# A change to a kernel

A Trainium2 kernel in raw Bass. Each change is traced through the code before it is run; then its result is given, and at the end why.

## The inputs

From the reference program:

~~~python
kernel_name = 'mk_flamingo_gated_d2_seqx_r8_d25e2c'
~~~

The reference program's inputs, by name, type and shape:

~~~text
x: float32 [8, 128, 256]
ctx_2048: float32 [8, 128, 256]
g_xattn: float32 [2]
g_ffn: float32 [2]
L0_xattn_ssm_kernel: float32 [16, 256]
L0_xattn_D: float32 [16]
L0_ffn_w_gate: float32 [256, 64]
L0_ffn_w_shared_up: float32 [256, 128]
L0_ffn_w_shared_down: float32 [64, 256]
L0_ffn_w_up: float32 [64, 256, 64]
L0_ffn_w_down: float32 [64, 32, 256]
L1_xattn_time_decay: float32 [256]
L1_xattn_time_first: float32 [256]
L1_ffn_gate_weight: float32 [8, 256]
L1_ffn_w_gate: float32 [8, 176, 256]
L1_ffn_w_up: float32 [8, 176, 256]
L1_ffn_w_down: float32 [8, 256, 176]
L1_ffn_w_shared_gate: float32 [352, 256]
L1_ffn_w_shared_up: float32 [352, 256]
L1_ffn_w_shared_down: float32 [256, 352]
~~~

## The kernel

This version passes the check below. Parts that the changes do not touch are left out, as marked.

~~~python
from contextlib import ExitStack
import concourse.bass as bass
from concourse import mybir
F32 = mybir.dt.float32
F32R = mybir.dt.float32r
BF16 = mybir.dt.bfloat16
U32 = mybir.dt.uint32
I32 = mybir.dt.int32
ALU = mybir.AluOpType
ACT = mybir.ActivationFunctionType
AX = mybir.AxisListType
P = 128
B, R, C = 8, 128, 256
NT = C // P
HEADS, HD = 16, 8
HG = 4
NHG = HEADS // HG
HB = B // 2
KW = HD * HD
BLK = NT * HG
LN_EPS = 1e-5
KT = 3
CP = KT * P
# ... lines 24 to 26 left out
WD0 = [min(CE0, ES0 - a) * H0 for a in range(0, ES0, CE0)]
CH0 = len(WD0)
UW0 = 2 * sum(WD0)
NK0 = sum(-(-w // P) for w in WD0)
E1, H1, TOP1, HS1 = 8, 176, 2, 352
ES1 = E1 + HS1 // H1
CF1 = CP // ES1
WD1 = [ES1 * min(CF1, H1 - a) for a in range(0, H1, CF1)]
CH1 = len(WD1)
UW1 = 2 * sum(WD1)
NK1 = sum(-(-w // P) for w in WD1)
Q1 = CH0 * B
L0 = 4
W0 = NT * UW0 + NK0 * C
NP0 = 16
PC0 = W0 // NP0
NPZ, NPL = 1, 6
GR1 = 4
NU1 = GR1 * B
PCU1 = NT * UW1 // NU1
ND1 = NK1
DPR = 3 * KT
D1_OVER = -(-DPR * C // (2 * CP))
DP0 = ND1 - KT - 2
DOWNS0 = [list(range(a, b)) for a, b in ((0, 0), (0, 0), (0, 3), (3, 5), (5, 7), (7, DP0))]
Z0_POOL = (0, 1, 2, 3)
LAG = 3
Q_END = Q1 + CH1 * B
DOWNS1 = [list(range(DP0 + a, DP0 + b)) for a, b in ((0, 1), (1, 3), (3, ND1 - DP0), (0, 0), (0, 0))]
PIECES0 = (1, 2, 4, 5)
SPLITS0 = (0, 1, 3, 4)
RT0, RT1 = 11, 11
EK, EV, WK = 4, 2, 8
Y0 = 4
S_GATE, S_TD, S_FS = 0, 4, 4 + NT
S_WG0 = S_FS + NT
S_WG1 = S_WG0 + NT * E0
SMALL = S_WG1 + NT * E1
def build(nc, small_d, x, ctx_t, ctx_rev, conv_pad, w0, w1, taps_d, out):
    es = ExitStack()
    with es:
        def sb(name, shape, dt=F32, stack=es):
            return stack.enter_context(nc.sbuf_tensor(name, shape, dt))
        def pb(name, shape):
            return es.enter_context(nc.psum_tensor(name, shape, F32))
        def sem(name):
            return es.enter_context(nc.semaphore(name))
# ... lines 74 to 79 left out
        xs = sb("xs", [P, B, C])
# ... lines 81 to 84 left out
        w0_lo = sb("w0_lo", [P, W0], F32R)
# ... lines 86 to 96 left out
        bst = sb("bst", [P, 6])
        mv = sb("mv", [P, 2])
        ve = sb("ve", [P, 1])
# ... lines 100 to 108 left out
        tz = sb("tz", [P, 2, HG, 2 * P], stack=a_stage)
        z = sb("z", [P, NT, HG, B * KW], stack=a_stage)
        qt = sb("qt", [P, NT, B, R], stack=a_stage)
        prod = sb("prod", [P, 4, B * KW], stack=a_stage)
        oc = sb("oc", [P, NT, B, R], stack=a_stage)
# ... lines 114 to 156 left out
        U = [pb(f"U{i}", [P, 2, 512]) for i in range(2)]
        HT = [pb(f"HT{i}", [P, 512]) for i in range(2)]
        DN = pb("DN", [P, 512])
        M0 = pb("M0", [P, 512])
        Y = [U[0][:, 0, :], U[0][:, 1, :], U[1][:, 0, :], U[1][:, 1, :]]
        M = [M0, HT[0], HT[1], DN] + Y
        TURN, LG, PS = M0[:, 0:C], M0[:, C:C + E0], M0[:, C + E0:C + 2 * E0]
        g1 = g[:, :, E0 - E1:E0 - E1 + ES1]
        LG1 = M0[:, C:C + E1]
        def up0(low, t, a, b):
            return (w0_hi, w0_lo)[low][:, t * UW0 + a:t * UW0 + b]
        def up1(low, t, a, b):
            return (w1u_hi, w1u_lo)[low][:, t * UW1 + a:t * UW1 + b]
        def down0(low, k):
            return (w0_hi, w0_lo)[low][:, NT * UW0 + k * C:NT * UW0 + (k + 1) * C]
        def down1_at(k):
            return (k // DPR) * UW0 + (k % DPR) * C
        def down1(low, k):
            return (w0_hi, w0_lo)[low][:, down1_at(k):down1_at(k) + C]
        ctx_in = [sem(f"ctx_in{i}") for i in range(NT)]
        x_in = [sem(f"x_in{i}") for i in range(2)]
        small_in, ct_in, out_done = sem("small_in"), sem("ct_in"), sem("out_done")
        toep0_in, toep_in = sem("toep0_in"), sem("toep_in")
        w0_in = [sem(f"w0_in{i}") for i in range(L0)]
        w1_in = [sem(f"w1_in{i}") for i in range(L0)]
        down1_in = [sem(f"down1_in{j}") for j in range(CH1)]
        pad_in, with_d, taps_out = sem("pad_in"), sem("with_d"), sem("taps_out")
        memset_ok, const_ok, iota_ok = sem("memset_ok"), sem("const_ok"), sem("iota_ok")
        passed_dve, passed_pool = sem("passed_dve"), sem("passed_pool")
        setup_dve, setup_act = sem("setup_dve"), sem("setup_act")
        s0_hi, s0_lo = sem("s0_hi"), sem("s0_lo")
        s1_hi, s1_lo = sem("s1_hi"), sem("s1_lo")
        qstep, qvar_ok, qrstd_ok, qn_ok = sem("qstep"), sem("qvar_ok"), sem("qrstd_ok"), sem("qn_ok")
        qT_ps, qT_ok = sem("qT_ps"), sem("qT_ok")
        z_dve, z_pool, z0_pool = sem("z_dve"), sem("z_pool"), sem("z0_pool")
        conv_ps, oc_ok = sem("conv_ps"), sem("oc_ok")
        prod_ok = sem("prod_ok")
        oT_ps, x1_ok = sem("oT_ps"), sem("x1_ok")
        ln_step, var_ok, rstd_ok, xn_ok = sem("ln_step"), sem("var_ok"), sem("rstd_ok"), sem("xn_ok")
        xT_ps, xT_ok, xT_hi_ok, xT_lo_ok = sem("xT_ps"), sem("xT_ok"), sem("xT_hi_ok"), sem("xT_lo_ok")
        lg_ps, nmx_ok, exp_ok, route, mask_ok = sem("lg_ps"), sem("nmx_ok"), sem("exp_ok"), sem("route"), sem("mask_ok")
        pos_ps, g_ok, run_ok = sem("pos_ps"), sem("g_ok"), sem("run_ok")
        up_ps, sil_ok, av_ok, hw_ok = sem("up_ps"), sem("sil_ok"), sem("av_ok"), sem("hw_ok")
        hT_ps, hT_hi_ok, hT_lo_ok, down_ps = sem("hT_ps"), sem("hT_hi_ok"), sem("hT_lo_ok"), sem("down_ps")
        x2_ok, x4_ok, pad_ok, hpad_ok = sem("x2_ok"), sem("x4_ok"), sem("pad_ok"), sem("hpad_ok")
        ln2_step, var2_ok, rstd2_ok, xn2_ok = sem("ln2_step"), sem("var2_ok"), sem("rstd2_ok"), sem("xn2_ok")
        kT_ps, ek_ok, ev_ok, wk = sem("kT_ps"), sem("ek_ok"), sem("ev_ok"), sem("wk")
        y_ok, yT_ps, x3_ok = sem("y_ok"), sem("yT_ps"), sem("x3_ok")
        block = es.enter_context(nc.Block())
        def tiles(width):
            return -(-width // P)
        def width0(j, last=False):
            return WD0[j] if j < CH0 else (WD1 if last else WD0)[j - CH0]
        def width1(j):
            return WD1[j % CH1]
        def pieces0(columns):
            return -(-columns // PC0)
        def z_dve_count(hg, h):
            own = [i for i in range(HG) if i not in Z0_POOL]
            return HG + len(own) * (hg - 1) + own.index(h) + 1 if hg else h + 1
        def dyn(t, b):
            if isinstance(b, int):
                return t[:, b]
            return t[:, bass.ds(b, 1)].rearrange("p o c -> p (o c)")
        def ctx_of(b):
            if isinstance(b, int):
                return ct[:, :, b, :]
            return ct[:, :, bass.ds(b, 1), :].rearrange("p t o r -> p t (o r)")
        @block.sync
        def _(sp):
            def toeplitz(hg, signal):
                src = bass.AP(taps_d.tensor, hg * (HG * 3 * P), [[1, P], [3 * P, HG], [1, 2 * P]])
                sp.dma_start(tz[:, hg % 2], src).then_inc(signal, 16)
            sp.dma_start(padded[:], conv_pad).then_inc(pad_in, 16)
            sp.dma_start(cr[:, 0], ctx_rev[:, 0]).then_inc(ctx_in[0], 16)
            sp.wait_ge(with_d, 1)
            sp.dma_start(taps_d, padded[:, 0:3 * P]).then_inc(taps_out, 16)
            for i in range(2):
                half = slice(i * HB, (i + 1) * HB)
                sp.dma_start(xs[:, half], x[half].rearrange("b r c -> r b c")).then_inc(x_in[i], 16)
            sp.wait_ge(taps_out, 16)
            toeplitz(0, toep0_in)
            sp.dma_start(small[:], small_d).then_inc(small_in, 16)
            sp.dma_start(cr[:, 1], ctx_rev[:, 1]).then_inc(ctx_in[1], 16)
            toeplitz(1, toep_in)
            for i in range(L0):
                part = slice(i * W0 // L0, (i + 1) * W0 // L0)
                sp.dma_start(w0_raw[:, part], w0[:, part]).then_inc(w0_in[i], 16)
            for hg in range(2, NHG):
                sp.wait_ge(toep_in, 16 * (hg - 1))
                sp.wait_ge(conv_ps, BLK * (hg - 1))
                toeplitz(hg, toep_in)
            sp.wait_ge(x1_ok, B)
            for i in range(L0):
                part = slice(i * NT * UW1 // L0, (i + 1) * NT * UW1 // L0)
                sp.dma_start(w1_raw[:, part], w1[:, part]).then_inc(w1_in[i], 16)
                if i == 0:
                    sp.dma_start(ct[:], ctx_t).then_inc(ct_in, 16)
            sp.wait_ge(up_ps, CH0 * (B - 1) + D1_OVER)
            for j in range(CH1):
                at, src, n = down1_at(KT * j), NT * UW1 + KT * j * C, tiles(WD1[j]) * C
                sp.dma_start(w0_raw[:, at:at + n], w1[:, src:src + n])\
                    .then_inc(down1_in[j], 16)
            with sp.Fori(0, B) as b:
                sp.wait_ge(x4_ok, b + 1)
                sp.dma_start(out[bass.ds(b, 1)].rearrange("b r c -> r (b c)"), dyn(xs, b)).then_inc(out_done, 16)
            sp.wait_ge(out_done, 16 * B)
        @block.gpsimd
        def _(pool):
# ... lines 266 to 275 left out
            pool.wait_ge(const_ok, 4)
            def z_of(t, hg, h, signal):
                rows = cr[:, t, :, bass.ds(hg * (HG * HD) + h * HD, HD)]
                pool.tensor_tensor(z[:, t, h, :].rearrange("p (b i j) -> p b i j", b=B, i=HD),
                                   rows.unsqueeze(3).to_broadcast([P, B, HD, HD]),
                                   rows.unsqueeze(2).to_broadcast([P, B, HD, HD]), ALU.mult).then_inc(signal, 1)
            def low0(m):
                pool.wait_ge(s0_hi, m + 1)
                at = bass.ds(m * PC0, PC0)
                pool.tensor_tensor(w0_lo[:, at], w0_raw[:, at], w0_hi[:, at].bitcast(F32),
                                   ALU.subtract).then_inc(s0_lo, 1)
            for i in range(2):
                half = slice(i * HB, (i + 1) * HB)
                pool.wait_ge(qvar_ok, i + 1)
                pool.tensor_tensor(rsq[:, half], veq[:, half], nhalf[:, half], ALU.pow).then_inc(qrstd_ok, 1)
            pool.wait_ge(ctx_in[1], 16)
            for h in range(HG):
                z_of(1, 0, h, z_pool)
            pool.wait_ge(ctx_in[0], 16)
            with pool.Fori(0, NHG - 1) as hg:
                for h in range(HG):
                    pool.wait_ge(conv_ps, BLK * hg + NT * (h + 1))
                    z_of(1, hg + 1, h, z_pool)
                    if h in Z0_POOL:
                        z_of(0, hg + 1, h, z0_pool)
                    if h < NPZ:
                        low0(NPZ * hg + h)
            for m in range(NPZ * (NHG - 1), NP0 - NPL):
                low0(m)
            def rstd(n):
                pool.wait_ge(var_ok, n + 1)
                pool.tensor_tensor(rs[:], ve[:], nhalf[:, 0:1], ALU.pow).then_inc(rstd_ok, 1)
            def rstd2(b):
                pool.wait_ge(var2_ok, b + 1)
                pool.tensor_tensor(rs2[:], ve2[:], nhalf[:, 0:1], ALU.pow).then_inc(rstd2_ok, 1)
            def xT_low(n, par):
                pool.wait_ge(xT_hi_ok, n + 1)
                pool.tensor_tensor(xT_lo[:, par], xT[:], xT_hi[:, par].bitcast(F32), ALU.subtract)\
                    .then_inc(xT_lo_ok, 1)
            def weigh(q, par, weights, experts, width):
                pool.wait_ge(av_ok, q + 1)
                if not (isinstance(q, int) and q < 2):
                    pool.wait_ge(hT_ps, q - 1)
                pool.tensor_tensor(hw[:, par, 0:width].rearrange("p (e h) -> p e h", e=experts),
                                   av[:, 0:width].rearrange("p (e h) -> p e h", e=experts),
                                   weights.unsqueeze(2).to_broadcast([P, experts, width // experts]), ALU.mult)\
                    .then_inc(hw_ok, 1)
            def weigh0(q, c, par):
                experts = WD0[c] // H0
                weigh(q, c % 2, g[:, par, c * CE0:c * CE0 + experts], experts, WD0[c])
            def weigh1(q, c, par):
                weigh(q, (CH1 * par + c) % 2, g1[:, par, :], ES1, WD1[c])
            def low_up1(m):
                pool.wait_ge(s1_hi, m + 1)
                at = bass.ds(m * PCU1, PCU1)
                pool.tensor_tensor(w1u_lo[:, at], w1_raw[:, at], w1u_hi[:, at].bitcast(F32),
                                   ALU.subtract).then_inc(s1_lo, 1)
            def with_values(b):
                pool.wait_ge(ct_in, 16)
                pool.wait_ge(ek_ok, EK * b + EK)
                pool.tensor_tensor(ev[:], ek[:], ctx_of(b), ALU.mult).then_inc(ev_ok, 1)
                pool.tensor_tensor(own_v[:], own_k[:], ctx_of(b), ALU.mult).then_inc(ev_ok, 1)
            def divided(b):
                pool.wait_ge(kT_ps, b + 1)
                pool.sem_inc(passed_pool, 1)
                pool.tensor_copy(yt[:, :, 0:1], ctx_of(b)[:, :, 0:1]).then_inc(y_ok, 1)
                pool.wait_ge(wk, WK * b + WK)
                pool.tensor_tensor(yt[:, :, 1:R], own_v[:, :, 1:R], ek[:, :, 1:R], ALU.mult).then_inc(y_ok, 1)
            def low_down1(k):
                pool.wait_ge(s1_hi, NU1 + k + 1)
                at = down1_at(k)
                pool.tensor_tensor(w0_lo[:, at:at + C], w0_raw[:, at:at + C], w0_hi[:, at:at + C].bitcast(F32),
                                   ALU.subtract).then_inc(s1_lo, 1)
            def step0(b, par, first, last):
                q = CH0 * b + LAG
                for k in range(CH0):
                    c, tile_par = (k + LAG) % CH0, par if k < CH0 - LAG else 1 - par
                    if k == 0:
                        if not first:
                            rstd2(b - 1)
                        rstd(b + 1)
                    if k == 1:
                        xT_low(b + 1, 1 - par)
                    if k == 2 and first:
                        low0(NP0 - 1)
                    if k == CH0 - LAG:
                        pool.wait_ge(g_ok, b + 2)
                    if k == 4 and not first:
                        divided(b - 1)
                    (weigh1 if last and c < LAG else weigh0)(q + k, c, tile_par)
                    if k == 2 and not first:
                        with_values(b - 1)
                    if last:
                        for m in DOWNS0[k]:
                            low_down1(m)
                    elif first and k > 1:
                        for m in (2 * k - 4, 2 * k - 3):
                            low_up1(m)
                    elif not first and k in PIECES0:
                        low_up1(GR1 * b + (GR1 + PIECES0.index(k)))
            rstd(0)
            low0(NP0 - NPL)
            xT_low(0, 0)
            low0(NP0 - NPL + 1)
            low0(NP0 - NPL + 2)
            pool.wait_ge(g_ok, 1)
            for c in range(LAG):
                weigh0(c, c, 0)
                if c < LAG - 1:
                    low0(NP0 - LAG + c)
            step0(0, 0, True, False)
            with pool.Fori(0, (B - 2) // 2) as i:
                for k in range(2):
                    step0(2 * i + (k + 1), 1 - k, False, False)
            step0(B - 1, 1, False, True)
            def step1(b, par, first, last):
                q = CH1 * b + (Q1 + LAG)
                for k in range(CH1 if not last else CH1 - LAG):
                    if k == 0:
                        if first:
                            rstd2(B - 1)
                        if not last:
# ... lines 398 to 402 left out
                    if k == 4 and first:
                        divided(B - 1)
                    weigh1(q + k, (k + LAG) % CH1, par if k < CH1 - LAG else 1 - par)
                    if first:
                        for m in DOWNS1[k]:
                            low_down1(m)
                    if k == 1 and first:
                        with_values(B - 1)
            step1(0, 0, True, False)
            with pool.Fori(0, (B - 2) // 2) as i:
                for k in range(2):
# ... lines 414 to 416 left out
        def _(act):
# ... lines 418 to 432 left out
            def turned(n, par):
                act.wait_ge(xT_ps, n + 1)
                act.activation(xT[:].rearrange("p t r -> p (t r)"), TURN, ACT.Copy).then_inc(xT_ok, 1)
                act.activation(xT_hi[:, par].rearrange("p t r -> p (t r)"), TURN, ACT.Copy).then_inc(xT_hi_ok, 1)
            def exp0(b):
                act.wait_ge(lg_ps, b + 1)
                act.activation(es0[:], LG, ACT.Exp, scale=-1.0).then_inc(exp_ok, 1)
            def exp1(b):
                act.wait_ge(nmx_ok, b + 1)
                act.activation(es0[:, 0:E1], LG1, ACT.Exp, bias=nmx[:, 0:1]).then_inc(exp_ok, 1)
            def ek_of(b):
                act.wait_ge(kT_ps, b + 1)
                act.wait_ge(setup_dve, 4)
                for dst, bias in ((ek, nmax), (own_k, umin)):
                    for t in range(NT):
                        act.activation(dst[:, t, :], TURN[:, t * R:(t + 1) * R], ACT.Exp, bias=bias[:, t:t + 1])\
                            .then_inc(ek_ok, 1)
            def silu(q, par, width):
                act.wait_ge(up_ps, q + 1)
                if not (isinstance(q, int) and q == 0):
                    act.wait_ge(av_ok, q)
                act.activation(sil[:, 0:width], U[par][:, 0, 0:width], ACT.Silu).then_inc(sil_ok, 1)
            def high(q, par, width):
                act.wait_ge(hT_ps, q + 1)
                if not (isinstance(q, int) and q < 2):
                    act.wait_ge(down_ps, q - 1)
                n = tiles(width) * P
                act.activation(hT_hi[:, par, 0:n], HT[par][:, 0:n], ACT.Copy).then_inc(hT_hi_ok, 1)
            def split_up1(m):
                at = bass.ds(m * PCU1, PCU1)
                act.activation(w1u_hi[:, at], w1_raw[:, at], ACT.Copy).then_inc(s1_hi, 1)
            def split_down1(k):
                if k % KT == 0:
                    act.wait_ge(down1_in[k // KT], 16)
                at = down1_at(k)
                act.activation(w0_hi[:, at:at + C], w0_raw[:, at:at + C], ACT.Copy).then_inc(s1_hi, 1)
            def step0(b, par, first, last):
                q = CH0 * b + LAG
                for k in range(CH0):
                    silu(q + k, (k + LAG) % 2, width0(k + LAG, last))
                    if k == 1:
                        turned(b + 1, 1 - par)
                    high(q + (k - 2), (k + LAG) % 2, width0(k + 1, last))
                    if last:
                        for m in DOWNS0[k]:
                            split_down1(m)
                    elif first and k > 1:
                        if k == 2:
                            act.wait_ge(w1_in[0], 16)
                        for m in (2 * k - 4, 2 * k - 3):
                            split_up1(m)
                    elif not first and k in SPLITS0:
                        split_up1(GR1 * b + (GR1 + SPLITS0.index(k)))
                    if k == 1:
                        if last:
                            exp1(0)
                        else:
                            exp0(b + 1)
                        if not first:
                            ek_of(b - 1)
# ... lines 493 to 504 left out
            def step1(b, par, first, last):
# ... lines 506 to 520 left out
                if last:
                    high(Q_END - 2, (Q_END - 2) % 2, WD1[CH1 - 2])
                    high(Q_END - 1, (Q_END - 1) % 2, WD1[CH1 - 1])
            step1(0, 0, True, False)
            with act.Fori(0, (B - 2) // 2) as i:
                for k in range(2):
                    step1(2 * i + (k + 1), 1 - k, False, False)
            step1(B - 1, 1, False, True)
        @block.tensor
        def _(pe):
            def turn(dst, src):
                return pe.transpose(dst, src, ident[:])
            pe.wait_ge(const_ok, 4)
            def q_turn(b):
                pe.wait_ge(qn_ok, b + 1)
                if b >= 4:
                    pe.wait_ge(qT_ok, b - 3)
                for t in range(NT):
                    mm = turn(M[b % 4][:, t * P:(t + 1) * P], qn[:, b, t * P:(t + 1) * P])
                mm.then_inc(qT_ps, 1)
            def conv(hg, h, t):
                k = NT * h + t
                tap, bank = tz[:, hg % 2, h], Y[k % Y0]
                if t == 0:
                    if h == 0:
                        if hg == 0:
                            pe.wait_ge(toep0_in, 16)
                        else:
                            pe.wait_ge(toep_in, 16 * hg)
                    if hg > 0 and h in Z0_POOL:
                        pe.wait_ge(z0_pool, len(Z0_POOL) * (hg - 1) + Z0_POOL.index(h) + 1)
                    else:
                        pe.wait_ge(z_dve, z_dve_count(hg, h))
                pe.wait_ge(prod_ok, BLK * hg + k + 1)
                if t == 0:
                    mm = pe.matmul(bank, tap[:, 0:P], z[:, 0, h, :], start=True, stop=True)
                else:
                    pe.matmul(bank, tap[:, P:2 * P], z[:, 0, h, :], start=True, stop=False)
                    pe.wait_ge(z_pool, HG * hg + h + 1)
                    mm = pe.matmul(bank, tap[:, 0:P], z[:, 1, h, :], start=False, stop=True)
                mm.then_inc(conv_ps, 1)
            conv(0, 0, 0)
            for b in range(B):
                q_turn(b)
            conv(0, 0, 1)
            for hg in range(NHG):
                for h in range(1 if hg == 0 else 0, HG):
                    for t in range(NT):
                        conv(hg, h, t)
            pe.wait_ge(oc_ok, BLK * NHG)
            for b in range(B):
                for t in range(NT):
                    mm = turn(M[b][:, t * P:(t + 1) * P], oc[:, t, b, :])
                mm.then_inc(oT_ps, 1)
            def pre(n):
                pe.wait_ge(xn_ok, n + 1)
                for t in range(NT):
                    mm = turn(TURN[:, t * P:(t + 1) * P], xn[:, t * P:(t + 1) * P])
                mm.then_inc(xT_ps, 1)
            def logits(n, w, dst):
                pe.wait_ge(xT_hi_ok, n + 1)
                if not (isinstance(n, int) and n == 0):
                    pe.wait_ge(exp_ok, n)
                for t in range(NT):
                    mm = pe.matmul(dst, xT[:, t, :], w[:, t, :], start=(t == 0), stop=(t == NT - 1))
                mm.then_inc(lg_ps, 1)
            def places(b):
                pe.wait_ge(mask_ok, b + 1)
                pe.wait_ge(run_ok, b + 1)
                pe.matmul(PS, tri[:], maskb[:], start=True, stop=False)
                pe.matmul(PS, ones[:], run[:], start=False, stop=True).then_inc(pos_ps, 1)
            def up(q, n, xpar, c, upar, w, widths):
                width = widths[c]
                if not (isinstance(q, int) and q < 2):
                    pe.wait_ge(av_ok, q - 1)
                if isinstance(q, int) and q < 2:
                    pe.wait_ge(x1_ok, B - 2 + 2 * q)
                if isinstance(q, int) and q < CH0:
                    pe.wait_ge(s0_lo, pieces0((NT - 1) * UW0 + 2 * (c * CP + width)))
# ... lines 600 to 602 left out
                for i, (xp, t, low) in enumerate(parts):
                    if c == 0 and i == 2 * NT:
                        pe.wait_ge(xT_lo_ok, n + 1)
                    for half in range(2):
                        a = 2 * c * widths[0] + half * width
                        mm = pe.matmul(U[upar][:, half, 0:width], xp[:, xpar, t, :], w(low, t, a, a + width),
                                       start=(i == 0), stop=(i == len(parts) - 1))
                mm.then_inc(up_ps, 1)
            def turn_h(q, par, width):
                pe.wait_ge(hw_ok, q + 1)
                if not (isinstance(q, int) and q < 2):
                    pe.wait_ge(hT_lo_ok, q - 1)
                for k in range(tiles(width)):
                    mm = turn(HT[par][:, k * P:(k + 1) * P], hw[:, par, k * P:(k + 1) * P])
                mm.then_inc(hT_ps, 1)
            def down(q, par, c, widths, w, free=None):
                n, chunks = tiles(widths[c]), len(widths)
                if isinstance(q, int) and q < CH0:
# ... lines 621 to 625 left out
                for i, (h, k, low) in enumerate(parts):
                    if i == 2 * n:
                        pe.wait_ge(hT_lo_ok, q + 1)
                    mm = pe.matmul(DN[:, 0:C], h[:, par, k * P:(k + 1) * P], w(low, c * KT + k),
                                   start=(c == 0 and i == 0), stop=(c == chunks - 1 and i == len(parts) - 1))
                mm.then_inc(down_ps, 1)
            def kT(b):
                pe.wait_ge(xn2_ok, b + 1)
                pe.wait_ge(xT_hi_ok, b + 3)
                for t in range(NT):
                    mm = turn(TURN[:, t * P:(t + 1) * P], xn2[:, t * P:(t + 1) * P])
                mm.then_inc(kT_ps, 1)
            def yT(b):
                pe.wait_ge(y_ok, 2 * b + 2)
                for t in range(NT):
                    mm = turn(TURN[:, t * P:(t + 1) * P], yt[:, t, :])
                mm.then_inc(yT_ps, 1)
            def step0(b, par, first, last):
                q = CH0 * b + LAG
                for k in range(CH0):
                    c = (k + LAG) % CH0
                    if k < CH0 - LAG:
                        up(q + k, b, par, c, c % 2, up0, WD0)
                    elif last:
                        if c == 0:
                            pe.wait_ge(s1_lo, NU1)
                        up(q + k, b + 1, 1 - par, c, c % 2, up1, WD1)
                    else:
                        up(q + k, b + 1, 1 - par, c, c % 2, up0, WD0)
                    turn_h(q + (k - 2), c % 2, width0(k + 1, last))
                    if k == 1:
                        pre(b + 1)
                    down(q + (k - LAG), (c + 1) % 2, k, WD0, down0, (x2_ok, b) if k == 0 and not first else None)
                    if k == 1:
                        if not first:
                            kT(b - 1)
                        logits(b + 1, wg1 if last else wg0, LG1 if last else LG)
                    if k == CH0 - LAG and not last:
                        places(b + 1)
                if not first:
                    yT(b - 1)
# ... lines 667 to 709 left out
        def _(dve):
            def after(ins, s, value):
                ins.then_inc(s, 1)
                dve.wait_ge(s, value)
                dve.sem_inc(passed_dve, 1)
# ... lines 715 to 719 left out
            dve.sem_inc(prod_ok, Y0)
            def z_of(hg, h):
                rows = cr[:, 0, :, bass.ds(hg * (HG * HD) + h * HD, HD)]
                dve.tensor_tensor(z[:, 0, h, :].rearrange("p (b i j) -> p b i j", b=B, i=HD),
                                  rows.unsqueeze(3).to_broadcast([P, B, HD, HD]),
                                  rows.unsqueeze(2).to_broadcast([P, B, HD, HD]), ALU.mult).then_inc(z_dve, 1)
            dve.wait_ge(ctx_in[0], 16)
            for h in range(HG):
                z_of(0, h)
            for i in range(2):
                half = range(i * HB, (i + 1) * HB)
                dve.wait_ge(x_in[i], 16)
                for b in half:
                    dve.bn_stats(bstq[:, b, :], xs[:, b, :]).then_inc(qstep, 1)
                dve.wait_ge(qstep, (2 * i + 1) * HB)
                dve.sem_inc(passed_dve, 1)
                for b in half:
                    dve.bn_aggr(mvq[:, b, :], bstq[:, b, :]).then_inc(qstep, 1)
                dve.wait_ge(qstep, (2 * i + 2) * HB)
                dve.tensor_scalar(veq[:, i * HB:(i + 1) * HB], mvq[:, i * HB:(i + 1) * HB, 1], LN_EPS, None,
                                  ALU.add).then_inc(qvar_ok, 1)
            for b in range(B):
                if b % HB == 0:
                    dve.wait_ge(qrstd_ok, b // HB + 1)
                dve.tensor_scalar(qn[:, b, :], xs[:, b, :], mvq[:, b, 0:1], rsq[:, b:b + 1],
                                  ALU.subtract, ALU.mult).then_inc(qn_ok, 1)
            dve.wait_ge(small_in, 16)
            dve.tensor_scalar(nmax[:], fs, 0.0, -1.0, ALU.max, ALU.mult).then_inc(setup_dve, 1)
            dve.tensor_scalar(umin[:], fs, 0.0, None, ALU.min).then_inc(setup_dve, 1)
            dve.tensor_scalar(tdc[:], td, 80.0, None, ALU.min).then_inc(setup_dve, 1)
            dve.wait_ge(qT_ok, B)
            def sum_rows(hg, k):
                h, t = k // NT, k % NT
                dve.wait_ge(prod_ok, BLK * hg + (k + 1 + Y0))
                dve.tensor_reduce(oc[:, t, :, bass.ds(hg * (HG * HD) + h * HD, HD)],
                                  prod[:, k % 4, :].rearrange("p (b i j) -> p b j i", b=B, i=HD),
                                  AX.X, ALU.add).then_inc(oc_ok, 1)
            def step(hg, last):
                for k in range(BLK):
                    h, t = k // NT, k % NT
                    dve.wait_ge(conv_ps, BLK * hg + (k + 1))
                    if k >= 4:
                        dve.wait_ge(oc_ok, BLK * hg + (k - 3))
                    q = qt[:, t, :, bass.ds(hg * (HG * HD) + h * HD, HD)]
                    dve.tensor_tensor(prod[:, k % 4, :].rearrange("p (b i j) -> p b i j", b=B, i=HD),
                                      Y[k % Y0].rearrange("p (b i j) -> p b i j", b=B, i=HD),
                                      q.unsqueeze(3).to_broadcast([P, B, HD, HD]), ALU.mult)\
                        .then_inc(prod_ok, 1)
                    if t == NT - 1 and not last and h not in Z0_POOL:
                        z_of(hg + 1, h)
                    if k > 0:
                        sum_rows(hg, k - 1)
                sum_rows(hg, BLK - 1)
                dve.wait_ge(oc_ok, BLK * (hg + 1))
            with dve.Fori(0, NHG - 1) as hg:
                step(hg, False)
            step(NHG - 1, True)
            def tile_of(b):
                return dyn(xs, b)
            def stats(n, b, ready, count):
                dve.wait_ge(ready, count)
                dve.sem_inc(passed_dve, 1)
                after(dve.bn_stats(bst[:], tile_of(b)), ln_step, 2 * n + 1)
                after(dve.bn_aggr(mv[:], bst[:]), ln_step, 2 * n + 2)
                dve.tensor_scalar(ve[:], mv[:, 1:2], LN_EPS, None, ALU.add).then_inc(var_ok, 1)
            def normed(n, b):
                if not (isinstance(n, int) and n == 0):
                    dve.wait_ge(xT_ps, n)
                dve.wait_ge(rstd_ok, n + 1)
                dve.tensor_scalar(xn[:], tile_of(b), mv[:, 0:1], rs[:, 0:1], ALU.subtract, ALU.mult)\
                    .then_inc(xn_ok, 1)
            def add_conv(b):
                dve.wait_ge(oT_ps, b + 1)
                dve.scalar_tensor_tensor(out=xs[:, b, :], in0=M[b][:, 0:C], scalar=gt[:, 0:1],
                                         in1=xs[:, b, :], op0=ALU.mult, op1=ALU.add).then_inc(x1_ok, 1)
            dve.wait_ge(setup_act, 3)
            add_conv(0)
            stats(0, 0, x1_ok, 1)
            add_conv(1)
            add_conv(2)
            normed(0, 0)
            for b in range(3, B):
                add_conv(b)
            dve.memset(run[:], 0.0).then_inc(run_ok, 1)
            dve.memset(sa[:, :, 0:1], 0.0).then_inc(pad_ok, 1)
            dve.memset(sb_[:, :, 0:1], 1.0).then_inc(pad_ok, 1)
            dve.memset(g[:, :, E0:ES0], 1.0).then_inc(pad_ok, 1)
            dve.wait_ge(pad_ok, 3)
            def best(top, experts, at):
                after(dve.max(v8[:], sc[:, 0:experts]), route, at + 1)
                after(dve.max_index(i8[:], v8[:], sc[:, 0:experts]), route, at + 2)
                after(dve.tensor_copy(f8[:], i8[:]), route, at + 3)
                dve.tensor_tensor(eq[:, 0:top, 0:experts],
                                  iota0[:, 0:experts].unsqueeze(1).to_broadcast([P, top, experts]),
                                  f8[:, 0:top].unsqueeze(2).to_broadcast([P, top, experts]),
                                  ALU.is_equal).then_inc(route, 1)
            def chosen(top, experts, at):
                dve.wait_ge(route, at + 4)
                after(dve.tensor_reduce(mask[:, 0:experts], eq[:, 0:top, 0:experts].rearrange("p k e -> p e k"),
                                        AX.X, ALU.add), route, at + 5)
            def route0(b):
                at = RT0 * b
                dve.wait_ge(exp_ok, b + 1)
                after(dve.tensor_scalar(sc[:], es0[:], 1.0, None, ALU.add), route, at + 1)
                after(dve.reciprocal(sc[:], sc[:]), route, at + 2)
                best(TOP0, E0, at + 2)
            def chosen0(b):
                chosen(TOP0, E0, RT0 * b + 2)
                dve.tensor_copy(maskb[:], mask[:]).then_inc(mask_ok, 1)
            def scores0(b):
                at = RT0 * b + 7
                dve.tensor_tensor(msc[:], mask[:], sc[:], ALU.mult).then_inc(route, 1)
                dve.tensor_reduce(den[:], v8[:, 0:TOP0], AX.X, ALU.add).then_inc(route, 1)
                dve.wait_ge(route, at + 2)
                dve.reciprocal(rden[:], den[:]).then_inc(route, 1)
            def weights0(b, par):
                at = RT0 * b + 10
                dve.wait_ge(pos_ps, b + 1)
                if not (isinstance(b, int) and b == 0):
                    dve.wait_ge(hw_ok, CH0 * b - CH0 + 1)
                dve.wait_ge(route, at)
                after(dve.scalar_tensor_tensor(out=g[:, par, 0:E0], in0=PS, scalar=float(CAP0), in1=msc[:],
                                               op0=ALU.is_lt, op1=ALU.mult), route, at + 1)
                dve.tensor_scalar(g[:, par, 0:E0], g[:, par, 0:E0], rden[:, 0:1], None, ALU.mult).then_inc(g_ok, 1)
                dve.tensor_tensor(run[:], run[:], maskb[:], ALU.add).then_inc(run_ok, 1)
            def logit_max(b):
                dve.wait_ge(lg_ps, b + (B + 1))
                dve.tensor_reduce(nmx[:], LG1, AX.X, ALU.max, negate=True).then_inc(nmx_ok, 1)
            def route1(b):
                at = RT1 * b + RT0 * B
                dve.wait_ge(exp_ok, b + (B + 1))
                after(dve.tensor_reduce(den[:], es0[:, 0:E1], AX.X, ALU.add), route, at + 1)
                after(dve.reciprocal(rden[:], den[:]), route, at + 2)
                after(dve.tensor_scalar(sc[:, 0:E1], es0[:, 0:E1], rden[:, 0:1], None, ALU.mult), route, at + 3)
                best(TOP1, E1, at + 3)
            def weights1(b, par):
                at = RT1 * b + RT0 * B
                chosen(TOP1, E1, at + 3)
                dve.tensor_tensor(msc[:, 0:E1], mask[:, 0:E1], sc[:, 0:E1], ALU.mult).then_inc(route, 1)
                dve.tensor_reduce(den[:], v8[:, 0:TOP1], AX.X, ALU.add).then_inc(route, 1)
                dve.wait_ge(route, at + 10)
                after(dve.reciprocal(rden[:], den[:]), route, at + 11)
                dve.tensor_scalar(g1[:, par, 0:E1], msc[:, 0:E1], rden[:, 0:1], None, ALU.mult).then_inc(g_ok, 1)
            def act_of(q, par, width):
                dve.wait_ge(sil_ok, q + 1)
                if not (isinstance(q, int) and q == 0):
                    dve.wait_ge(hw_ok, q)
                dve.tensor_tensor(av[:, 0:width], sil[:, 0:width], U[par][:, 1, 0:width], ALU.mult).then_inc(av_ok, 1)
            def low(q, par, width):
                dve.wait_ge(hT_hi_ok, q + 1)
                n = tiles(width) * P
                dve.tensor_tensor(hT_lo[:, par, 0:n], HT[par][:, 0:n], hT_hi[:, par, 0:n].bitcast(F32),
                                  ALU.subtract).then_inc(hT_lo_ok, 1)
            def add(q, b, gate, done):
                dve.wait_ge(down_ps, q)
                dve.scalar_tensor_tensor(out=tile_of(b), in0=DN[:, 0:C], scalar=gt[:, gate:gate + 1],
                                         in1=tile_of(b), op0=ALU.mult, op1=ALU.add).then_inc(done, 1)
            def stats2(b):
                dve.wait_ge(x2_ok, b + 1)
                dve.sem_inc(passed_dve, 1)
                after(dve.bn_stats(bst2[:], tile_of(b)), ln2_step, 2 * b + 1)
            def variance2(b):
                after(dve.bn_aggr(mv2[:], bst2[:]), ln2_step, 2 * b + 2)
                dve.tensor_scalar(ve2[:], mv2[:, 1:2], LN_EPS, None, ALU.add).then_inc(var2_ok, 1)
            def normed2(b):
                dve.wait_ge(rstd2_ok, b + 1)
                dve.tensor_scalar(xn2[:], tile_of(b), mv2[:, 0:1], rs2[:, 0:1], ALU.subtract, ALU.mult)\
                    .then_inc(xn2_ok, 1)
            def scan(b, dst, src, ready):
                dve.wait_ge(*ready)
                for t in range(NT):
                    dve.tensor_tensor_scan(dst[:, t, 1:R + 1], dc[:, t:t + 1].to_broadcast([P, R]),
                                           src[:, t, :], 0.0, ALU.mult, ALU.add).then_inc(wk, 1)
            def denominator(b):
                dve.wait_ge(wk, WK * b + 2)
                dve.wait_ge(ev_ok, EV * b + 1)
                dve.tensor_tensor(ek[:], own_k[:], sb_[:, :, 0:R], ALU.add).then_inc(wk, 1)
            def numerator(b):
                dve.wait_ge(wk, WK * b + 6)
                dve.wait_ge(ev_ok, EV * b + EV)
                dve.tensor_tensor(own_v[:], own_v[:], sa[:, :, 0:R], ALU.add).then_inc(wk, 1)
            def inverse(b, t):
                dve.wait_ge(wk, WK * b + 3)
                dve.reciprocal(ek[:, t, :], ek[:, t, :]).then_inc(wk, 1)
            def add_y(b):
                dve.wait_ge(yT_ps, b + 1)
                dve.scalar_tensor_tensor(out=tile_of(b), in0=TURN, scalar=gt[:, 1:2],
                                         in1=tile_of(b), op0=ALU.mult, op1=ALU.add).then_inc(x3_ok, 1)
            def step0(b, par, first, last):
                q = CH0 * b + LAG
                def act(k):
                    act_of(q + k, (k + LAG) % 2, width0(k + LAG, last))
                def low_of(k):
                    low(q + (k - 2), (k + LAG) % 2, width0(k + 1, last))
                if not first:
                    stats2(b - 1)
                    variance2(b - 1)
                if last:
                    stats(B, 0, x3_ok, 1)
                else:
                    stats(b + 1, b + 1, x1_ok, B)
                act(0)
                if not first:
                    normed2(b - 1)
                normed(b + 1, 0 if last else b + 1)
                low_of(0)
                act(1)
                low_of(1)
                if last:
                    logit_max(0)
                    route1(0)
                else:
                    route0(b + 1)
                act(2)
                low_of(2)
                if last:
                    weights1(0, 1 - par)
                else:
                    chosen0(b + 1)
                if not first:
                    scan(b - 1, sb_, ek, (ek_ok, b * EK))
                    denominator(b - 1)
                act(3)
                low_of(3)
                if not last:
                    scores0(b + 1)
                if not first:
                    inverse(b - 1, 0)
                    scan(b - 1, sa, ev, (ev_ok, EV * b - 1))
                if not last:
                    weights0(b + 1, 1 - par)
                if not first:
                    numerator(b - 1)
                    inverse(b - 1, 1)
                act(4)
                low_of(4)
                act(5)
                low_of(5)
                add(q + LAG, b, 2, x2_ok)
                if not first:
                    add_y(b - 1)
# ... lines 961 to 976 left out
                def act(k):
                    act_of(q + k, (CH1 * par + LAG + k) % 2, width1(k + LAG))
                def low_of(k):
                    low(q + (k - 2), (CH1 * par + LAG + k) % 2, width1(k + 1))
# ... lines 981 to 1025 left out
_SHAPE = (B, R, C)
def kernel(x, ctx_2048, g_xattn, g_ffn, L0_xattn_ssm_kernel, L0_xattn_D, L0_ffn_w_gate, L0_ffn_w_shared_up,
# ... lines 1028 to 1034 left out
    def channels_first(a):
        return a.reshape(NT, P, -1).transpose(1, 0, 2).reshape(P, -1)
    def rows_first(a):
        return a.reshape(-1, P, C).transpose(1, 0, 2).reshape(P, -1)
# ... lines 1039 to 1045 left out
    def gate_value(gate, value, widths):
        ends = np.cumsum(widths)
        return channels_first(np.concatenate([w[:, e - n:e] for e, n in zip(ends, widths) for w in (gate, value)],
                                             axis=1))
    def padded_rows(w):
        return rows_first(np.concatenate([w, np.zeros((-len(w) % P, C), f32)]))
# ... lines 1052 to 1057 left out
    def by_chunk(experts, shared):
        w = np.concatenate([experts, shared]).reshape(ES1, H1, C)
        return [w[:, a:a + CF1].reshape(-1, C) for a in range(0, H1, CF1)]
# ... lines 1061 to 1064 left out
    def on_all(a):
        return np.broadcast_to(np.asarray(a).reshape(1, -1), (P, np.size(a)))
# ... lines 1067 to 1074 left out
    args = [nc.dram_tensor(k, v.shape, F32, kind="ExternalInput").ap() for k, v in arrays.items()]
    args.append(nc.dram_tensor("taps_with_d", (HEADS, 3 * P), F32, kind="Internal").ap())
    args.append(nc.dram_tensor("out_x", _SHAPE, F32, kind="ExternalOutput").ap())
# ... lines 1078 to 1081 left out
~~~

## The check

Each version is built for the chip and then run in the instruction-level simulator with its race detector on. The run must end, and the outputs must be finite and agree with the reference within bounds. A version can fail by a data race, a semaphore race, a deadlock, NaN or inf, wrong values, a read of memory that it has not written, or a refusal by the build. The simulator fills memory that was never written with NaN and refuses most reads of bytes that still belong to an earlier tile.

## Change 1, to the kernel above

~~~diff
--- before.py
+++ after.py
@@ -40,7 +40,7 @@
 W0 = NT * UW0 + NK0 * C
 NP0 = 16
 PC0 = W0 // NP0
-NPZ, NPL = 1, 6
+NPZ, NPL = 1, 7
 GR1 = 4
 NU1 = GR1 * B
 PCU1 = NT * UW1 // NU1
@@ -49,7 +49,6 @@
 D1_OVER = -(-DPR * C // (2 * CP))
 DP0 = ND1 - KT - 2
 DOWNS0 = [list(range(a, b)) for a, b in ((0, 0), (0, 0), (0, 3), (3, 5), (5, 7), (7, DP0))]
-Z0_POOL = (0, 1, 2, 3)
 LAG = 3
 Q_END = Q1 + CH1 * B
 DOWNS1 = [list(range(DP0 + a, DP0 + b)) for a, b in ((0, 1), (1, 3), (3, ND1 - DP0), (0, 0), (0, 0))]
@@ -189,8 +188,9 @@
         qstep, qvar_ok, qrstd_ok, qn_ok = sem("qstep"), sem("qvar_ok"), sem("qrstd_ok"), sem("qn_ok")
         qT_ps, qT_ok = sem("qT_ps"), sem("qT_ok")
         z_dve, z_pool, z0_pool = sem("z_dve"), sem("z_pool"), sem("z0_pool")
-        conv_ps, oc_ok = sem("conv_ps"), sem("oc_ok")
+        conv_ps, oc_ok, oc0_ok = sem("conv_ps"), sem("oc_ok"), sem("oc0_ok")
         prod_ok = sem("prod_ok")
+        first_ok = sem("first_ok")
         oT_ps, x1_ok = sem("oT_ps"), sem("x1_ok")
         ln_step, var_ok, rstd_ok, xn_ok = sem("ln_step"), sem("var_ok"), sem("rstd_ok"), sem("xn_ok")
         xT_ps, xT_ok, xT_hi_ok, xT_lo_ok = sem("xT_ps"), sem("xT_ok"), sem("xT_hi_ok"), sem("xT_lo_ok")
@@ -211,9 +211,6 @@
             return WD1[j % CH1]
         def pieces0(columns):
             return -(-columns // PC0)
-        def z_dve_count(hg, h):
-            own = [i for i in range(HG) if i not in Z0_POOL]
-            return HG + len(own) * (hg - 1) + own.index(h) + 1 if hg else h + 1
         def dyn(t, b):
             if isinstance(b, int):
                 return t[:, b]
@@ -234,8 +231,9 @@
             for i in range(2):
                 half = slice(i * HB, (i + 1) * HB)
                 sp.dma_start(xs[:, half], x[half].rearrange("b r c -> r b c")).then_inc(x_in[i], 16)
-            sp.wait_ge(taps_out, 16)
-            toeplitz(0, toep0_in)
+                if i == 0:
+                    sp.wait_ge(taps_out, 16)
+                    toeplitz(0, toep0_in)
             sp.dma_start(small[:], small_d).then_inc(small_in, 16)
             sp.dma_start(cr[:, 1], ctx_rev[:, 1]).then_inc(ctx_in[1], 16)
             toeplitz(1, toep_in)
@@ -296,8 +294,7 @@
                 for h in range(HG):
                     pool.wait_ge(conv_ps, BLK * hg + NT * (h + 1))
                     z_of(1, hg + 1, h, z_pool)
-                    if h in Z0_POOL:
-                        z_of(0, hg + 1, h, z0_pool)
+                    z_of(0, hg + 1, h, z0_pool)
                     if h < NPZ:
                         low0(NPZ * hg + h)
             for m in range(NPZ * (NHG - 1), NP0 - NPL):
@@ -356,8 +353,8 @@
                         rstd(b + 1)
                     if k == 1:
                         xT_low(b + 1, 1 - par)
-                    if k == 2 and first:
-                        low0(NP0 - 1)
+                    if k in (1, 2) and first:
+                        low0(NP0 - 3 + k)
                     if k == CH0 - LAG:
                         pool.wait_ge(g_ok, b + 2)
                     if k == 4 and not first:
@@ -382,7 +379,7 @@
             for c in range(LAG):
                 weigh0(c, c, 0)
                 if c < LAG - 1:
-                    low0(NP0 - LAG + c)
+                    low0(NP0 - NPL + LAG + c)
             step0(0, 0, True, False)
             with pool.Fori(0, (B - 2) // 2) as i:
                 for k in range(2):
@@ -538,37 +535,45 @@
                 for t in range(NT):
                     mm = turn(M[b % 4][:, t * P:(t + 1) * P], qn[:, b, t * P:(t + 1) * P])
                 mm.then_inc(qT_ps, 1)
-            def conv(hg, h, t):
+            def conv_own(hg, h, t):
                 k = NT * h + t
-                tap, bank = tz[:, hg % 2, h], Y[k % Y0]
                 if t == 0:
                     if h == 0:
                         if hg == 0:
                             pe.wait_ge(toep0_in, 16)
                         else:
                             pe.wait_ge(toep_in, 16 * hg)
-                    if hg > 0 and h in Z0_POOL:
-                        pe.wait_ge(z0_pool, len(Z0_POOL) * (hg - 1) + Z0_POOL.index(h) + 1)
+                    if hg > 0:
+                        pe.wait_ge(z0_pool, HG * (hg - 1) + h + 1)
                     else:
-                        pe.wait_ge(z_dve, z_dve_count(hg, h))
+                        pe.wait_ge(z_dve, h + 1)
+                    pe.wait_ge(prod_ok, BLK * hg + k + 1)
+                    pe.matmul(Y[k % Y0], tz[:, hg % 2, h, 0:P], z[:, 0, h, :], start=True, stop=True)\
+                        .then_inc(conv_ps, 1)
+                else:
+                    pe.wait_ge(z_pool, HG * hg + h + 1)
+                    pe.matmul(Y[k % Y0], tz[:, hg % 2, h, 0:P], z[:, 1, h, :], start=False, stop=True)\
+                        .then_inc(conv_ps, 1)
+            def conv_first(hg, h):
+                k = NT * h + 1
                 pe.wait_ge(prod_ok, BLK * hg + k + 1)
-                if t == 0:
-                    mm = pe.matmul(bank, tap[:, 0:P], z[:, 0, h, :], start=True, stop=True)
-                else:
-                    pe.matmul(bank, tap[:, P:2 * P], z[:, 0, h, :], start=True, stop=False)
-                    pe.wait_ge(z_pool, HG * hg + h + 1)
-                    mm = pe.matmul(bank, tap[:, 0:P], z[:, 1, h, :], start=False, stop=True)
-                mm.then_inc(conv_ps, 1)
-            conv(0, 0, 0)
+                pe.matmul(Y[k % Y0], tz[:, hg % 2, h, P:2 * P], z[:, 0, h, :], start=True, stop=False)
+            conv_own(0, 0, 0)
+            conv_first(0, 0)
             for b in range(B):
                 q_turn(b)
-            conv(0, 0, 1)
+            conv_own(0, 0, 1)
             for hg in range(NHG):
                 for h in range(1 if hg == 0 else 0, HG):
-                    for t in range(NT):
-                        conv(hg, h, t)
-            pe.wait_ge(oc_ok, BLK * NHG)
+                    conv_own(hg, h, 0)
+                    conv_first(hg, h)
+                    conv_own(hg, h, 1)
             for b in range(B):
+                if b == 0:
+                    pe.wait_ge(oc_ok, BLK * NHG - NT)
+                    pe.wait_ge(oc0_ok, NT)
+                if b == 1:
+                    pe.wait_ge(oc_ok, BLK * NHG)
                 for t in range(NT):
                     mm = turn(M[b][:, t * P:(t + 1) * P], oc[:, t, b, :])
                 mm.then_inc(oT_ps, 1)
@@ -748,32 +753,44 @@
             dve.tensor_scalar(umin[:], fs, 0.0, None, ALU.min).then_inc(setup_dve, 1)
             dve.tensor_scalar(tdc[:], td, 80.0, None, ALU.min).then_inc(setup_dve, 1)
             dve.wait_ge(qT_ok, B)
-            def sum_rows(hg, k):
+            def weighted(hg, k, batches, signal):
                 h, t = k // NT, k % NT
-                dve.wait_ge(prod_ok, BLK * hg + (k + 1 + Y0))
-                dve.tensor_reduce(oc[:, t, :, bass.ds(hg * (HG * HD) + h * HD, HD)],
-                                  prod[:, k % 4, :].rearrange("p (b i j) -> p b j i", b=B, i=HD),
-                                  AX.X, ALU.add).then_inc(oc_ok, 1)
-            def step(hg, last):
-                for k in range(BLK):
-                    h, t = k // NT, k % NT
+                n = batches.stop - batches.start
+                q = qt[:, t, batches, bass.ds(hg * (HG * HD) + h * HD, HD)]
+                at = slice(batches.start * KW, batches.stop * KW)
+                dve.tensor_tensor(prod[:, k % 4, at].rearrange("p (b i j) -> p b i j", b=n, i=HD),
+                                  Y[k % Y0][:, at].rearrange("p (b i j) -> p b i j", b=n, i=HD),
+                                  q.unsqueeze(3).to_broadcast([P, n, HD, HD]), ALU.mult).then_inc(signal, 1)
+            def sum_rows(hg, k, batches, signal):
+                h, t = k // NT, k % NT
+                at = slice(batches.start * KW, batches.stop * KW)
+                dve.tensor_reduce(oc[:, t, batches, bass.ds(hg * (HG * HD) + h * HD, HD)],
+                                  prod[:, k % 4, at].rearrange("p (b i j) -> p b j i",
+                                                               b=batches.stop - batches.start, i=HD),
+                                  AX.X, ALU.add).then_inc(signal, 1)
+            every = slice(0, B)
+            def step(hg, units):
+                for k in range(units):
                     dve.wait_ge(conv_ps, BLK * hg + (k + 1))
                     if k >= 4:
                         dve.wait_ge(oc_ok, BLK * hg + (k - 3))
-                    q = qt[:, t, :, bass.ds(hg * (HG * HD) + h * HD, HD)]
-                    dve.tensor_tensor(prod[:, k % 4, :].rearrange("p (b i j) -> p b i j", b=B, i=HD),
-                                      Y[k % Y0].rearrange("p (b i j) -> p b i j", b=B, i=HD),
-                                      q.unsqueeze(3).to_broadcast([P, B, HD, HD]), ALU.mult)\
-                        .then_inc(prod_ok, 1)
-                    if t == NT - 1 and not last and h not in Z0_POOL:
-                        z_of(hg + 1, h)
+                    weighted(hg, k, every, prod_ok)
                     if k > 0:
-                        sum_rows(hg, k - 1)
-                sum_rows(hg, BLK - 1)
-                dve.wait_ge(oc_ok, BLK * (hg + 1))
+                        dve.wait_ge(prod_ok, BLK * hg + (k + Y0))
+                        sum_rows(hg, k - 1, every, oc_ok)
+                dve.wait_ge(prod_ok, BLK * hg + (units + Y0))
+                sum_rows(hg, units - 1, every, oc_ok)
+                dve.wait_ge(oc_ok, BLK * hg + units)
             with dve.Fori(0, NHG - 1) as hg:
-                step(hg, False)
-            step(NHG - 1, True)
+                step(hg, BLK)
+            step(NHG - 1, BLK - NT)
+            ends = range(BLK - NT, BLK)
+            dve.wait_ge(conv_ps, BLK * NHG)
+            for k in ends:
+                weighted(NHG - 1, k, slice(0, 1), first_ok)
+            for i, k in enumerate(ends):
+                dve.wait_ge(first_ok, i + 1)
+                sum_rows(NHG - 1, k, slice(0, 1), oc0_ok)
             def tile_of(b):
                 return dyn(xs, b)
             def stats(n, b, ready, count):
@@ -793,12 +810,22 @@
                 dve.scalar_tensor_tensor(out=xs[:, b, :], in0=M[b][:, 0:C], scalar=gt[:, 0:1],
                                          in1=xs[:, b, :], op0=ALU.mult, op1=ALU.add).then_inc(x1_ok, 1)
             dve.wait_ge(setup_act, 3)
+            weighted(NHG - 1, ends[0], slice(1, B), prod_ok)
             add_conv(0)
-            stats(0, 0, x1_ok, 1)
-            add_conv(1)
-            add_conv(2)
+            weighted(NHG - 1, ends[1], slice(1, B), prod_ok)
+            dve.wait_ge(x1_ok, 1)
+            dve.sem_inc(passed_dve, 1)
+            dve.bn_stats(bst[:], xs[:, 0, :]).then_inc(ln_step, 1)
+            dve.wait_ge(prod_ok, BLK * NHG - 1 + Y0)
+            sum_rows(NHG - 1, ends[0], slice(1, B), oc_ok)
+            dve.wait_ge(ln_step, 1)
+            dve.sem_inc(passed_dve, 1)
+            after(dve.bn_aggr(mv[:], bst[:]), ln_step, 2)
+            dve.tensor_scalar(ve[:], mv[:, 1:2], LN_EPS, None, ALU.add).then_inc(var_ok, 1)
+            dve.wait_ge(prod_ok, BLK * NHG + Y0)
+            sum_rows(NHG - 1, ends[1], slice(1, B), oc_ok)
             normed(0, 0)
-            for b in range(3, B):
+            for b in range(1, B):
                 add_conv(b)
             dve.memset(run[:], 0.0).then_inc(run_ok, 1)
             dve.memset(sa[:, :, 0:1], 0.0).then_inc(pad_ok, 1)
~~~

### Trace

1. Hunks in order.
 - `NPL` goes 6 to 7, `Z0_POOL` and `z_dve_count` go: splits of `w0_lo`, counts of `z_dve`, `z0_pool`.
 - New semaphores `oc0_ok`, `first_ok`.
 - SP: `toeplitz(0, toep0_in)` moves between the two `xs` loads.
 - Pool: `z_of(0, hg + 1, h, z0_pool)` unconditional; `low0` pieces re-placed around `weigh0` and in `step0` at k = 1, 2.
 - PE: `conv` becomes `conv_own` and `conv_first`; the output transposes get staged waits on `oc_ok` and `oc0_ok`.
 - DVE: `weighted` and `sum_rows` take a batch slice; the last two units of the last group are cut into batch 0 and batches 1 to 7; `stats(0, ...)` is written out by hand; `add_conv(1)` and `(2)` move after `normed(0, 0)`.

2. SP. Does the new wait between the `xs` loads close a cycle? `taps_out` is raised by a DMA already issued after `with_d`, so nothing depends on the second `xs` half. `toeplitz(0)` still follows `sp.wait_ge(taps_out, 16)`. The later `toeplitz(hg)` waits for `conv_ps` 8*(hg-1), which is every matmul of group hg-2, the `conv_first` ones included, since the matmul that increments comes after them. Closed.

3. Pool `z`. All four heads were already in `Z0_POOL`, so `z0_pool` reaches HG*(hg-1)+h+1 exactly as PE now waits. DVE wrote `z[:, 0, h]` only for hg = 0, and PE waits `z_dve` h+1 there. The overwrite of `z[:, 0, h]` waits `conv_ps` 8*hg+2*(h+1). That count comes after `conv_first(hg, h)`, because TensorE's matmuls complete in program order by the Trainium skill's TensorE page.

4. `low0` pieces. NP0 - NPL = 9. The Fori gives m = 0, 1, 2; the range gives 3 to 8; then 9, `xT_low`, 10, 11; after `weigh0` c = 0 and 1 come `NP0 - NPL + LAG + c` = 12 and 13; in `step0`, `NP0 - 3 + k` gives 14 at k = 1 and 15 at k = 2. All sixteen, once, in rising order, so `s0_lo` still counts a prefix.

5. Can the later pieces deadlock PE? The widths of chunk set 0 sit partly in left-out lines. `CH0` is six by `DOWNS0`, and a chunk has at most 384 columns. With six full chunks W0 = 13824 and PC0 = 864. `up` then needs pieces 7, 8, 8, 9, 10, 11; a down that waits for its own rows would need about 12, 13, 14, 15, 16, 16. Twelve pieces exist before `weigh0(0)`. Fourteen exist before `step0`, where `down(0)` and `down(1)` run.
 Piece 14 now sits after `xT_low(1)`, which needs `pre(1)`; PE issues `pre(1)` in k = 1 after `turn_h(2)` and before `down(1)`. So the 15th count never waits on a down later than `down(0)`. `down(0)` would have to need 15 of 16 pieces to close a ring, although its rows are the first of the down part. Piece 15 keeps its place. No ring.

6. `conv_first` and `conv_own`. Group 0, head 0: `conv_own(0,0,0)` writes Y[0], then `conv_first(0,0)` opens Y[1] with `start=True`, then eight `q_turn`s write M0, HT0, HT1, DN, then `conv_own(0,0,1)` adds with `start=False`. Could the turns clear Y[1]'s written bits? The Trainium skill's PSUM page makes a zero region one bank by the quadrants written, and Y[1] is `U[0][:, 1, :]`, another bank.
 Bank reuse: `prod_ok` starts at 4, so unit 4 waits for 5, the product of unit 0. `conv_first` waits the same way for k = 2h+1, and its partner follows it in the same bank. In group 1, k = 0, the wait is for 9, the product of unit 4, which last used Y[0]. The DVE read waits `conv_ps` k+1, raised only by the second matmul. Right.

7. DVE main loop. At k = 1 the wait is `prod_ok` 8*hg+5, unit 0's product; after the loop 8*hg+12 for units = 8. Both match the old k+1+Y0. `prod[:, k % 4]` is rewritten at k >= 4 after `oc_ok` 8*hg+k-3; groups are closed by `oc_ok` 8*hg+units.

8. Last group. `step(3, 6)` ends with `oc_ok` 30 and `prod_ok` 34. Then `conv_ps` 32, two batch 0 products on `first_ok`, each waited before its sum, giving `oc0_ok` 2. Slots 2 and 3 were last read by units 2 and 3, covered by `oc_ok` 30. Then batches 1 to 7: `prod_ok` 35 equals `BLK * NHG - 1 + Y0`, and 36 equals `BLK * NHG + Y0`. The sums bring `oc_ok` to 32. PE's largest `prod_ok` wait is 32, so the split cannot satisfy one early.

9. PE transposes. Batch 0 waits `oc_ok` 30 and `oc0_ok` 2: every column of `oc[:, t, 0, :]` is written. Meanwhile DVE writes `oc[:, t, 1:8, 120:128]`, whose lowest element in tile t is 128+120, past batch 0's 128. No overlap. M[0] is `M0`, while DVE reads Y[2] and Y[3]. M[6] and M[7] are those banks, but b = 1 waits `oc_ok` 32 first, and those sums follow the products. The `M` banks of `q_turn` were drained, since DVE passed `qT_ok` 8 before any `oc_ok`.

10. Does the PE and DVE order hang? DVE needs `oT_ps` 1 for `add_conv(0)`, which needs only counts already raised. `normed(0, 0)` needs Pool's `rstd(0)`, fed by `var_ok`, raised earlier. `add_conv(1)` needs b = 1, which needs `oc_ok` 32, issued before `normed`. No cycle.

11. Hand-written stats. `ln_step` goes 1 after `bn_stats`, 2 after `bn_aggr`, as `stats(0)` did. `bst` is read after the wait for 1, `mv` after the wait for 2. `passed_dve` rises three times, as before. `x1_ok` still counts b = 0 to 7 in order, so `up`'s waits of 6 and 8 still free U[0] and U[1]. `pre(0)` overwrites M0 only after `xn_ok`, which follows `x1_ok` 1.

12. Operands. With n = 1 or 7 the patterns `[P, n, 8, 8]` stay three free dims, one PSUM input. `Y[k % Y0][:, at]` is a two-dim view. The output `[P, n, 8]` matches the reduction over X.

13. Stage overlap. `prod`, `qt`, `oc` live in `a_stage`, so do later tensors take those bytes sooner than the tail accesses end? `w1_raw` waits `x1_ok` 8. ACT's `xT` comes after PE passed `oc_ok` 32; the `memset`s come after `oT_ps` 8. `bst`, `mv`, `ve` are outside the stage. Only `xn` is written (by `normed`) while the last `sum_rows` may be unfinished; its declaration is left out. No printed line places it over `prod` or `oc`.

14. The riskiest new access is batch 0's transpose beside the running sums of batches 1 to 7; `pe.wait_ge(oc0_ok, NT)` and the disjoint slices close it. No fault found; the remaining doubt is the unseen layout of `xn`. The forecast is that the version passes.

Verdict before the run: it passes the check (chance of passing: 86 in 100).

### Result

The version passed the check.

## Why change 1 passed

A near version read memory that it had not written, or went out of bounds:

~~~text
RuntimeError: Attempt to read data for sbuf tensor w0_lo (id: 10) accessed memory that's potentially conflicting with
  - w0_raw (line 68, 
~~~

From that version to this one:

~~~diff
--- before.py
+++ after.py
@@ -354,6 +354,6 @@
                     if k == 1:
                         xT_low(b + 1, 1 - par)
-                    if k == 2 and first:
-                        low0(NP0 - 1)
+                    if k in (1, 2) and first:
+                        low0(NP0 - 3 + k)
                     if k == CH0 - LAG:
                         pool.wait_ge(g_ok, b + 2)
@@ -380,5 +380,5 @@
                 weigh0(c, c, 0)
                 if c < LAG - 1:
-                    low0(NP0 - LAG + c)
+                    low0(NP0 - NPL + LAG + c)
             step0(0, 0, True, False)
             with pool.Fori(0, (B - 2) // 2) as i:
@@ -792,9 +792,4 @@
                 dve.wait_ge(first_ok, i + 1)
                 sum_rows(NHG - 1, k, slice(0, 1), oc0_ok)
-            for k in ends:
-                weighted(NHG - 1, k, slice(1, B), prod_ok)
-            for i, k in enumerate(ends):
-                dve.wait_ge(prod_ok, BLK * NHG - NT + i + 1 + Y0)
-                sum_rows(NHG - 1, k, slice(1, B), oc_ok)
             def tile_of(b):
                 return dyn(xs, b)
@@ -816,10 +811,20 @@
                                          in1=xs[:, b, :], op0=ALU.mult, op1=ALU.add).then_inc(x1_ok, 1)
             dve.wait_ge(setup_act, 3)
+            weighted(NHG - 1, ends[0], slice(1, B), prod_ok)
             add_conv(0)
-            stats(0, 0, x1_ok, 1)
-            add_conv(1)
-            add_conv(2)
+            weighted(NHG - 1, ends[1], slice(1, B), prod_ok)
+            dve.wait_ge(x1_ok, 1)
+            dve.sem_inc(passed_dve, 1)
+            dve.bn_stats(bst[:], xs[:, 0, :]).then_inc(ln_step, 1)
+            dve.wait_ge(prod_ok, BLK * NHG - 1 + Y0)
+            sum_rows(NHG - 1, ends[0], slice(1, B), oc_ok)
+            dve.wait_ge(ln_step, 1)
+            dve.sem_inc(passed_dve, 1)
+            after(dve.bn_aggr(mv[:], bst[:]), ln_step, 2)
+            dve.tensor_scalar(ve[:], mv[:, 1:2], LN_EPS, None, ALU.add).then_inc(var_ok, 1)
+            dve.wait_ge(prod_ok, BLK * NHG + Y0)
+            sum_rows(NHG - 1, ends[1], slice(1, B), oc_ok)
             normed(0, 0)
-            for b in range(3, B):
+            for b in range(1, B):
                 add_conv(b)
             dve.memset(run[:], 0.0).then_inc(run_ok, 1)
~~~

The change most easily breaks in the hand-placed list of `low0` pieces, because `NPL` goes from 6 to 7 while several calls name pieces by offset. The Pool loops make pieces 0 to 8, then 9, 10 and 11 are named. `low0(NP0 - NPL + LAG + c)` makes 12 and 13, and `low0(NP0 - 3 + k)` at k = 1 and 2 makes 14 and 15. All sixteen are written once in rising order, so a count of `s0_lo` still means a finished prefix of `w0_lo`.

The near version kept `low0(NP0 - LAG + c)`, which gives 13 and 14, and `low0(NP0 - 1)`, which gives 15. Piece 12 was never written and `s0_lo` could reach only 15. Piece 13 raised the thirteenth count, so a wait for 13 could pass with piece 12 unwritten. Its message, a read of `w0_lo` over bytes potentially conflicting with `w0_raw`, fits that hole. The likely reader is a `down` matmul, because with the widths that step 5 assumes the up part ends inside piece 10; the message names no instruction and part of `down` is left out.

The rule, that a count stands for a prefix only if every piece is issued once and in order, comes from the code. The refusal of such bytes comes from the check and its message. The near version's other differences, in the DVE tail, do not touch `w0_lo`.

On a chip. No chip run of this version is shown, and a pass in the simulator leaves that open.

The trace in hindsight. The forecast was right. Step 4 decided it: its list 0 to 8, then 9 to 15, recounts to all sixteen in rising order, exactly what the near version lacked at piece 12. One word is too strong: step 13 says that only `xn` is written while the last `sum_rows` may be unfinished, but `var_ok` is raised before that `sum_rows` is issued, so Pool's `rstd(0)` can write `rs` in the same window, and the declaration of `rs` is left out too. Step 5 rested on left-out lines: the widths of chunk set 0 and the wait inside `down`; the pass shows no ring stopped the run. Step 13 left the place of `xn` open; the pass settles that the checker saw no conflict there, nor at `rs`.

To carry over. When a constant that splits a sequence of counted pieces changes, list every piece index issued by the loops and by the hand-placed calls, and check that each appears once and in the order that the semaphore's waiters assume.
